# Rescheduling the tail of the graph kernel: the own-feature products, the late group's leaky pieces and the degree counts

A Trainium2 kernel in raw Bass, reviewed for correctness before it was run.

## The reference

~~~python
import numpy as np
import jax
import jax.numpy as jnp
def _softmax(x, axis=-1):
    return jax.nn.softmax(x, axis=axis)
def _gelu(x):
    return jax.nn.gelu(x, approximate=True)
def _silu(x):
    return jax.nn.silu(x)
def _sigmoid(x):
    return jax.nn.sigmoid(x)
def _layernorm(x, axis=-1, eps=1e-05):
    m = jnp.mean(x, axis=axis, keepdims=True)
    v = jnp.var(x, axis=axis, keepdims=True)
    return (x - m) / jnp.sqrt(v + eps)
def _scatter_add(tgt, idx, src, axis=0):
    return tgt.at[idx].add(src)
def _segment_sum(src, seg, n):
    return jax.ops.segment_sum(src, seg, n)
kernel_name = 'mk_gnn_preln_d1_gnn_r32_7c4d70'
def setup_inputs(seed: int=0):
    np.random.seed(seed)
    _w = jnp.asarray
    def _rec_inputs():
        import jax
        import jax.numpy as jnp
        _gk = jax.random.key(seed)
        x = -0.000202 + 1 * jax.random.normal(jax.random.fold_in(_gk, 1), (3125, 128), jnp.float32)
        _s = jax.random.randint(jax.random.fold_in(_gk, 2), (50000,), 0, 3125, jnp.int32)
        _d = jax.random.randint(jax.random.fold_in(_gk, 3), (50000,), 0, 3125, jnp.int32)
        _loop = jnp.arange(3125, dtype=jnp.int32)
        src = jnp.concatenate([_s, _d, _loop])
        dst = jnp.concatenate([_d, _s, _loop])
        _o = jnp.argsort(dst, stable=True)
        src = src[_o]
        dst = dst[_o]
        edge_attr_3 = -3.57403e-05 + 0.999761 * jax.random.normal(jax.random.fold_in(_gk, 12), (103125, 3), jnp.float32)
        return (x, src, dst, edge_attr_3)
    x, src, dst, edge_attr_3 = _rec_inputs()
    def _L0_gnn_setup():
        import jax, jax.numpy as jnp
        import numpy as np
        N_NODES = 50000
        N_EDGES = 50000
        IN_FEAT = 128
        INTER_DIM = 128
        OUT_FEAT = 128
        EDGE_DIM = 3
        LEAKY_SLOPE = 0.01
        key = jax.random.key(seed)
        k = jax.random.split(key, 7)
        h = jax.random.normal(k[0], (N_NODES, IN_FEAT), dtype=jnp.float32)
        edge_w = jax.random.normal(k[1], (N_EDGES, EDGE_DIM), dtype=jnp.float32)
        W1 = jax.random.normal(k[2], (INTER_DIM, IN_FEAT + EDGE_DIM), dtype=jnp.float32) * 0.1
        W2 = jax.random.normal(k[3], (OUT_FEAT, IN_FEAT + INTER_DIM), dtype=jnp.float32) * 0.1
        b2 = jax.random.normal(k[4], (OUT_FEAT,), dtype=jnp.float32) * 0.01
        src = jax.random.randint(k[5], (N_EDGES,), 0, N_NODES, dtype=jnp.int64) if jax.config.jax_enable_x64 else jax.random.randint(k[5], (N_EDGES,), 0, N_NODES, dtype=jnp.int32)
        dst = jax.random.randint(k[6], (N_EDGES,), 0, N_NODES, dtype=src.dtype)
        return {'h': h, 'edge_w': edge_w, 'W1': W1, 'W2': W2, 'b2': b2, 'src': src, 'dst': dst}
    _L0_gnn_all = _L0_gnn_setup()
    _L0_gnn_in = {k: v for k, v in _L0_gnn_all.items() if k in ('W1', 'W2', 'b2')}
    del _L0_gnn_all
    return {'x': x, 'src': src, 'dst': dst, 'edge_attr_3': edge_attr_3, 'L0_gnn_W1': _L0_gnn_in['W1'], 'L0_gnn_W2': _L0_gnn_in['W2'], 'L0_gnn_b2': _L0_gnn_in['b2']}
def reference(x, src, dst, edge_attr_3, L0_gnn_W1, L0_gnn_W2, L0_gnn_b2):
    import jax
    import jax.numpy as jnp
    def _L0_gnn_ref(h, edge_w, W1, W2, b2, src, dst):
        import jax, jax.numpy as jnp
        import numpy as np
        N_NODES = 50000
        N_EDGES = 50000
        IN_FEAT = 128
        INTER_DIM = 128
        OUT_FEAT = 128
        EDGE_DIM = 3
        LEAKY_SLOPE = 0.01
        n_nodes = h.shape[0]
        m = jnp.concatenate([h[src], edge_w], axis=1)
        t = jax.nn.leaky_relu(m @ W1.T, negative_slope=LEAKY_SLOPE)
        s = jax.ops.segment_sum(t, dst, num_segments=n_nodes)
        deg = jax.ops.segment_sum(jnp.ones((dst.shape[0],), dtype=h.dtype), dst, num_segments=n_nodes)
        h_N = s / jnp.maximum(deg, 1.0)[:, None]
        h_total = jnp.concatenate([h, h_N], axis=1)
        return jax.nn.relu(h_total @ W2.T + b2)
    h = jnp.maximum(_layernorm(x, axis=-1), 0.0)
    x = x + _L0_gnn_ref(h, edge_attr_3, L0_gnn_W1, L0_gnn_W2, L0_gnn_b2, src, dst)
    return x
_drawn_inputs = setup_inputs
def setup_inputs(seed=0):
    import zlib
    import numpy as np
    out = dict(_drawn_inputs(seed))
    spreads = {}
    factors = {'edge_attr_3': 4.252, 'L0_gnn_b2': 8.0}
    for name, (base, spread) in spreads.items():
        noise = np.random.default_rng([zlib.crc32(name.encode()), seed]).standard_normal(out[name].shape)
        drawn = base * np.exp(spread * noise) if base else spread * noise
        out[name] = jnp.asarray(drawn.astype(out[name].dtype))
    for name, factor in factors.items():
        out[name] = (out[name] * factor).astype(out[name].dtype)
    return out
~~~

## The kernel before

This version passed the check below.

Parts that the change does not touch are left out, as marked.

~~~python
import numpy as np
P = 128
NODES, EDGES, EDIM = 3125, 103125, 3
F = 128
SLOPE, EPS = 0.01, 1e-5
TPG = 7
GROUP = TPG * P
GROUPS = -(-EDGES // GROUP)
DMA_TILES = TPG - 1
LAST_TILES = -(-(EDGES - (GROUPS - 1) * GROUP) // P)
assert LAST_TILES < TPG
LAST_STAGED = GROUPS + 1
KE = TPG * EDIM
PAIRS = ((0, 0), (0, 1), (0, 2), (1, 0), (1, 1), (2, 0))
KS = len(PAIRS) * KE
assert KS <= P
LOOPED = 2 * ((GROUPS - 5) // 2)
LATE, LAST = GROUPS - 2, GROUPS - 1
LATE_CUT = 4
LATE_PIECES = ((0, LATE_CUT), (LATE_CUT, TPG))
assert LATE_CUT * F == 512
TILES = -(-NODES // P)
FULL = NODES // P
REST = NODES - FULL * P
TPC = 5
CHUNKS = TILES // TPC
NPAD = TILES * P
WIN = 64
SHIFT = 6
assert NPAD >= NODES + 1 + WIN - 1
BANK = 512
SLOT_CREDIT = 2
def build(nc, x, src_cols, src_last, dst_cols, dst_rows, edge_rows, split_signs, w1a, w1b_rows, w2a, w2b, b2, proj, src_narrow, out):
# ... lines 34 to 37 left out
    ALU, ACT, AX = mybir.AluOpType, mybir.ActivationFunctionType, mybir.AxisListType
    ds = bass.ds
    with ExitStack() as ctx:
        def sb(name, shape, dt=fp32):
            return ctx.enter_context(nc.sbuf_tensor(name, shape, dt))
        def sem(name):
            return ctx.enter_context(nc.semaphore(name))
# ... lines 45 to 81 left out
        ones_b = sb("ones_b", [P, P], bf16)
        sums = sb("sums", [F, 2, NPAD])
        last_i = sb("last_i", [GROUPS, P], i32)
        last_n = sb("last_n", [GROUPS, P], i16)
        src_all = sb("src_all", [P, 2, P], i16)
        node_of = sb("node_of", [P, TILES, P], i16)
        hot_t = sb("hot_t", [P, 2, TILES, P], bf16)
        p_parts = sb("p_parts", [P, TILES, 3, F], bf16)
        degree = sb("degree", [P, TILES])
        inv_degree = sb("inv_degree", [P, TILES])
        p_rest = norm
        res = norm
        def upper(a):
            return a.bitcast(bf16).rearrange("p (f h) -> p f h", h=2)[:, :, 1]
        ps = ctx.enter_context(nc.psum_tensor("ps", [P, 8, BANK], fp32))
        flat = ps[:, :, :].rearrange("p b c -> p (b c)")
        edge_ps = flat[:, 0:DMA_TILES * F]
        last_ps = [ps[:, 2, 0:F], ps[:, 3, 0:F]]
        sum_ps = [flat[:, 4 * BANK:4 * BANK + 2 * WIN], flat[:, 5 * BANK:5 * BANK + 2 * WIN]]
        sum_x = flat[:, 4 * BANK + 2 * P:4 * BANK + 2 * P + 2 * WIN]
        late_x = [flat[:, b * BANK + 3 * P:b * BANK + 3 * P + WIN] for b in (4, 5)]
        low_ps = flat[:, 6 * BANK:6 * BANK + TPG * F]
        count_ps = [ps[:, n, 0:WIN] for n in range(2)]
        count_x = [ps[:, n, WIN:2 * WIN] for n in range(2)]
        degree_cols = ps[:, 1, 4 * WIN:4 * WIN + TILES]
        wide = [flat[:, 2 * b * BANK:2 * b * BANK + TPC * P] for b in range(4)]
        x_in = [sem(f"x_in{c}") for c in range(CHUNKS)]
        rest_zero = sem("rest_zero")
        early, consts = sem("early"), sem("consts")
        w1_in, w2_in, b2_in = sem("w1_in"), sem("w2_in"), sem("b2_in")
        signs_in, w1b_in = sem("signs_in"), sem("w1b_in")
        w_resting, w_ready = sem("w_resting"), sem("w_ready")
        e_resting, split_ready = sem("e_resting"), sem("split_ready")
        src_in, dst_in, dstg_in = sem("src_in"), sem("dst_in"), sem("dstg_in")
        stats_done, mv_done, std_done, rstd_done = sem("stats_done"), sem("mv_done"), sem("std_done"), sem("rstd_done")
        norm_done, turned, h_done = sem("norm_done"), sem("turned"), sem("h_done")
        proj_ps, proj_sb, proj_out = sem("proj_ps"), sem("proj_sb"), sem("proj_out")
        u_ps, u_done, u_biased = sem("u_ps"), sem("u_done"), sem("u_biased")
        span_done, dif_done, trips_done, meta_in, dstf_done = (
            sem("span_done"), sem("dif_done"), sem("trips_done"), sem("meta_in"), sem("dstf_done"))
        narrow_in, narrowed, narrow_out = sem("narrow_in"), sem("narrowed"), sem("narrow_out")
        parts0, parts1, parts2 = sem("parts0"), sem("parts1"), sem("parts2")
        staged = sem("staged")
        pool_tick = sem("pool_tick")
        late_gathered = sem("late_gathered")
        gathered = [sem("gathered0"), sem("gathered1")]
        edge_in = [sem("edge_in0"), sem("edge_in1")]
        src_all_in = [sem("src_all_in0"), sem("src_all_in1")]
        edge_done, filled, picked, last_filled, hott_ready = (
            sem("edge_done"), sem("filled"), sem("picked"), sem("last_filled"), sem("hott_ready"))
        low_done, t_ready, rest_ready, parts_ready, hot_ready = (
            sem("low_done"), sem("t_ready"), sem("rest_ready"), sem("parts_ready"), sem("hot_ready"))
        sums_ready, summed = sem("sums_ready"), sem("summed")
        counts_ready, counted, all_counted = sem("counts_ready"), sem("counted"), sem("all_counted")
        xhot_ready, xsums_ready, xsummed = sem("xhot_ready"), sem("xsums_ready"), sem("xsummed")
        degree_ps, degree_done, inv_done = sem("degree_ps"), sem("degree_done"), sem("inv_done")
        fin_ps, fin_mean, fin_sum, fin_relu, out_done = sem("fin_ps"), sem("fin_mean"), sem("fin_sum"), sem("fin_relu"), sem("out_done")
        U_STEPS = -(-TILES // 4)
        U_BEFORE = 2
        U_EARLY = 2
        U_MIDDLE = 3
        OUT_TILES = BANK // F
        OUT_STEPS = -(-TILES // OUT_TILES)
        assert OUT_STEPS == 7
        def out_tiles(n):
            return n * OUT_TILES, min((n + 1) * OUT_TILES, TILES)
        def out_ps(n):
            lo, hi = out_tiles(n)
            return ps[:, n, 0:(hi - lo) * F].rearrange("p (t f) -> p t f", f=F)
        def on_pool(n):
            return n in (0, 2)
        POOL_RESTS = 4
        rest1 = [sem(f"rest1_{c}") for c in range(CHUNKS)]
        def take_first_part(engine, c):
            tiles = slice(c * TPC, (c + 1) * TPC)
            engine.tensor_tensor(p_rest[:, tiles, :], p_sb[:, tiles, :], p_parts[:, tiles, 0, :], ALU.subtract).then_inc(rest1[c], 1)
        fin_done = [sem(f"fin_done{n}") for n in range(OUT_STEPS)]
        block = ctx.enter_context(nc.Block())
        proj_rows = proj.rearrange("(t p) f -> p t f", p=P)
        out_rows = out[0:FULL * P, :].rearrange("(t p) f -> p t f", p=P)
        x_rows = x[0:FULL * P, :].rearrange("(t p) f -> p t f", p=P)
        @block.sync
        def _(sp):
            for c in range(CHUNKS):
                t1 = min((c + 1) * TPC, FULL)
                sp.dma_start(x_sb[:, c * TPC:t1, :], x_rows[:, c * TPC:t1, :]).then_inc(x_in[c], 16)
            sp.wait_ge(rest_zero, 1)
            sp.dma_start(x_sb[0:REST, FULL, :], x[FULL * P:NODES, :]).then_inc(x_in[CHUNKS - 1], 16)
            sp.dma_start(last_i[:, :], src_last).then_inc(narrow_in, 16)
            sp.dma_start(signs[:, :], split_signs).then_inc(signs_in, 16)
            sp.dma_start(w_raw[:, :], w1b_rows).then_inc(w1b_in, 16)
            sp.dma_start(src_sb[:, :], src_cols).then_inc(src_in, 16)
            for s in range(2):
                sp.dma_start(e_raw[:, s, :], edge_rows[s]).then_inc(edge_in[s], 16)
            sp.dma_start(dst_g[:, :], dst_rows).then_inc(dstg_in, 16)
            sp.dma_start(dst_i[:, :], dst_cols).then_inc(dst_in, 16)
            sp.wait_ge(narrowed, 1)
            sp.dma_start(src_narrow, last_n[:, :]).then_inc(narrow_out, 16)
            sp.wait_ge(narrow_out, 16)
            def load_sources(g, s):
                sp.dma_start(src_all[:, s, :], src_narrow[ds(g, 1), :].to_broadcast([P, P])).then_inc(src_all_in[s], 16)
            load_sources(0, 0)
            load_sources(1, 1)
            for c in range(CHUNKS):
                sp.wait_ge(proj_sb, c + 1)
                sp.dma_start(proj_rows[:, c * TPC:(c + 1) * TPC, :], p_sb[:, c * TPC:(c + 1) * TPC, :]).then_inc(proj_out, 16)
            def load_edges(g, s):
                sp.wait_ge(split_ready, g - 1)
                sp.dma_start(e_raw[:, s, :], edge_rows[ds(g, 1)].rearrange("a k e -> (a k) e")).then_inc(edge_in[s], 16)
            def next_sources(g, s):
                sp.wait_ge(hott_ready, g - 1)
                load_sources(g, s)
            for g in (2, 3):
                load_edges(g, g % 2)
            next_sources(2, 0)
            load_edges(4, 0)
            next_sources(3, 1)
            with sp.Fori(1, LOOPED // 2 + 1) as i:
                for s in (1, 0):
                    load_edges(i * 2 + 4 - s, s)
                    next_sources(i * 2 + 3 - s, 1 - s)
            for g in range(LOOPED + 1, LATE - 2):
                load_edges(g + 4, g % 2)
                next_sources(g + 3, (g + 1) % 2)
            for n in (1, 0, 3, 4, 2, 5, 6):
                sp.wait_ge(fin_done[n], 1)
                lo, hi = out_tiles(n)
                if lo < FULL:
                    sp.dma_start(out_rows[:, lo:min(hi, FULL), :], res[:, lo:min(hi, FULL), :]).then_inc(out_done, 16)
            sp.dma_start(out[FULL * P:NODES, :], res[0:REST, FULL, :]).then_inc(out_done, 16)
            sp.wait_ge(out_done, 16 * (-(-FULL // OUT_TILES) + 1))
        @block.gpsimd
        def _(pool):
# ... lines 215 to 248 left out
            for g in range(LOOPED, LAST):
                gather(g, g % 2, late=g == LATE)
            gather(LAST, LAST % 2, LAST_TILES)
            pool.wait_ge(b2_in, 16)
            for n in range(OUT_STEPS):
                lo, hi = out_tiles(n)
                pool.wait_ge(u_done, n + 1)
                nc.gpsimd.tensor_tensor(u_sb[:, lo:hi, :], u_sb[:, lo:hi, :],
                                        b2_all[:, :].unsqueeze(1).to_broadcast([P, hi - lo, F]), ALU.add).then_inc(u_biased, 1)
            for n in range(OUT_STEPS):
                if on_pool(n):
# ... lines 260 to 265 left out
        def _(act):
# ... lines 267 to 286 left out
            for c in range(CHUNKS):
# ... lines 288 to 295 left out
                nc.scalar.copy(p_parts[:, tiles, 0, :], projected).then_inc(parts0, 1)
            def keep_u(n):
                k = min(4, TILES - 4 * n)
                act.wait_ge(u_ps, n + 1)
                nc.scalar.copy(u_sb[:, 4 * n:4 * n + k, :], ps[:, 2 + n % 2, 0:k * P].rearrange("p (t f) -> p t f", t=k)).then_inc(u_done, 1)
            def fill(g, s):
                act.wait_ge(edge_done, g + 1)
                nc.scalar.copy(ring[:, s, 0:DMA_TILES, :].rearrange("p t f -> p (t f)"), edge_ps).then_inc(filled, 1)
            def fill_last(g, s):
                act.wait_ge(picked, g + 1)
                nc.scalar.copy(ring[:, s, DMA_TILES, :], last_ps[s]).then_inc(last_filled, 1)
            def low(g, s, uses):
                act.wait_ge(last_filled, g + 1)
                act.wait_ge(gathered[s], uses * 16 * DMA_TILES)
                if not (isinstance(g, int) and g == 0):
                    act.wait_ge(t_ready, g)
                nc.scalar.mul(low_ps, ring[:, s].rearrange("p t f -> p (t f)"), SLOPE).then_inc(low_done, 1)
            def late_low(n):
                s, (lo, hi) = LATE % 2, LATE_PIECES[n]
                if n == 0:
                    act.wait_ge(late_gathered, 16 * LATE_CUT)
                else:
                    act.wait_ge(last_filled, LATE + 1)
                    act.wait_ge(gathered[s], LATE // 2 * 16 * DMA_TILES + 16 * (DMA_TILES - LATE_CUT))
                act.wait_ge(t_ready, LATE)
                nc.scalar.mul(low_ps[:, lo * F:hi * F], ring[:, s, lo:hi].rearrange("p t f -> p (t f)"), SLOPE).then_inc(low_done, 1)
            def last_low(g, s, uses):
                act.wait_ge(gathered[s], (uses - 1) * 16 * DMA_TILES + 16 * LAST_TILES)
                act.wait_ge(t_ready, g)
                nc.scalar.mul(low_ps[:, 0:LAST_TILES * F], ring[:, s, 0:LAST_TILES].rearrange("p t f -> p (t f)"),
                              SLOPE).then_inc(low_done, 1)
            def refill(g, s):
                act.wait_ge(t_ready, g - 1)
                fill(g, s)
            fill(0, 0)
            for c in range(CHUNKS):
                second_part(c)
            fill(1, 1)
            fill_last(0, 0)
            act.wait_ge(parts0, CHUNKS)
            low(0, 0, 1)
            act.wait_ge(trips_done, 2)
            act.dma_start(meta[:, :, :], trips[:, :]).then_inc(meta_in, 16)
            refill(2, 0)
            fill_last(1, 1)
            with act.Fori(0, LOOPED // 2) as i:
                low(i * 2 + 1, 1, i + 1)
                refill(i * 2 + 3, 1)
                fill_last(i * 2 + 2, 0)
                low(i * 2 + 2, 0, i + 2)
                refill(i * 2 + 4, 0)
                fill_last(i * 2 + 3, 1)
            for g in range(LOOPED + 1, LATE):
                low(g, g % 2, g // 2 + 1)
                if g + 1 == LATE:
                    fill_last(g + 1, (g + 1) % 2)
                refill(g + 2, g % 2)
                if g + 1 < LATE:
                    fill_last(g + 1, (g + 1) % 2)
            for n in range(U_BEFORE):
                keep_u(n)
            for n in range(len(LATE_PIECES)):
                late_low(n)
            for n in range(U_BEFORE, U_STEPS):
                keep_u(n)
            last_low(LAST, LAST % 2, LAST // 2 + 1)
            act.wait_ge(inv_done, 1)
            for n in range(OUT_STEPS):
                act.wait_ge(fin_ps, n + 1)
                for t in range(*out_tiles(n)):
                    part = out_ps(n)[:, t % OUT_TILES, :]
                    nc.scalar.mul(part, part, inv_degree[:, t:t + 1]).then_inc(fin_mean, 1)
        @block.vector
        def _(dve):
            def normalize(c):
                tiles = slice(c * TPC, (c + 1) * TPC)
                dve.wait_ge(std_done, c + 1)
                nc.vector.reciprocal(rstd[:, tiles], std[:, tiles]).then_inc(rstd_done, 1)
                dve.wait_ge(rstd_done, c + 1)
                for t in range(c * TPC, (c + 1) * TPC):
                    nc.vector.tensor_scalar(norm[:, t, :], x_sb[:, t, :], mv[:, t, 0:1], rstd[:, t:t + 1],
                                            ALU.subtract, ALU.mult).then_inc(norm_done, 1)
            for c in range(CHUNKS):
                dve.wait_ge(x_in[c], 32 if c == CHUNKS - 1 else 16)
                for t in range(c * TPC, (c + 1) * TPC):
                    nc.vector.bn_stats(stats[:, t, :], x_sb[:, t, :]).then_inc(stats_done, 1)
                dve.wait_ge(stats_done, (c + 1) * TPC)
                for t in range(c * TPC, (c + 1) * TPC):
                    last = nc.vector.bn_aggr(mv[:, t, :], stats[:, t, :])
                last.then_inc(mv_done, 1)
                if c >= 1:
                    normalize(c - 1)
                if c == 1:
                    dve.wait_ge(narrow_in, 16)
                    nc.vector.tensor_copy(last_n[:, :], last_i[:, :]).then_inc(narrowed, 1)
            normalize(CHUNKS - 1)
            def stage(g, s):
                nc.vector.tensor_copy(idx[:, s, :], src_sb[:, ds(g * TPG, TPG)]).then_inc(staged, 1)
            def split_w(step):
                before, after, done = ((w_raw, w_rest, w_resting), (w_rest, w_split, w_ready))[step]
                if step > 0:
                    dve.wait_ge(w_resting, 1)
                nc.vector.scalar_tensor_tensor(after[:, :], upper(before[:, :]), signs[:, 2 + step:3 + step], before[:, :],
                                               ALU.mult, ALU.add).then_inc(done, 1)
            def split_edges(g, s, uses, step):
                if step == 0:
                    dve.wait_ge(edge_in[s], uses * 16)
                    before, after, done = e_raw, e_rest, e_resting
                else:
                    dve.wait_ge(e_resting, g + 1)
                    before, after, done = e_rest, e_split, split_ready
                nc.vector.scalar_tensor_tensor(after[:, s, :], upper(before[:, s, :]), signs[:, step:step + 1], before[:, s, :],
                                               ALU.mult, ALU.add).then_inc(done, 1)
            dve.wait_ge(signs_in, 16)
            dve.wait_ge(w1b_in, 16)
            split_w(0)
            split_edges(0, 0, 1, 0)
            split_w(1)
            split_edges(0, 0, 1, 1)
            dve.wait_ge(src_in, 16)
            stage(0, 0)
            stage(1, 1)
            def rest_part(c):
                dve.wait_ge(turned, c + 1)
                dve.wait_ge(proj_sb, c + 1)
                dve.wait_ge(parts0, c + 1)
                take_first_part(nc.vector, c)
# ... lines 423 to 466 left out
            at_reg = dve.alloc_register("at_reg")
            def leaky_parts(low_count, s, lo=0, hi=TPG, between=lambda step: None):
                msgs, whole, rest, least = (
                    a[:, s, lo:hi].rearrange("p t f -> p (t f)") for a in (ring, t_sb, t_rest, t_low))
                dve.wait_ge(low_done, low_count)
                nc.vector.tensor_tensor(whole, msgs, low_ps[:, lo * F:hi * F], ALU.max).then_inc(t_ready, 1)
                between(0)
                dve.wait_ge(t_ready, low_count)
# ... lines 475 to 489 left out
                        dve.wait_ge(summed, added)
                        dve.wait_ge(xsums_ready, extras)
                        add(at).then_inc(xsummed, 1)
                        dve.wait_ge(xsummed, extras)
            def least_node(g):
                return dve.value_load(meta[0:1, ds(g, 1), 0], min_val=0, max_val=NODES)
            def prepare_next(g, s, uses, sources=True):
                following = least_node(g + 1)
                one_hot(hot[:, 1 - s], g + 1, following).then_inc(hot_ready, 1)
                dve.reg_mov(base_reg, following)
                if sources:
                    dve.wait_ge(picked, g + 2)
                    one_hot_sources(g + 3, 1 - s, uses)
            def group(g, s, uses, full=True):
                base = dve.snap(base_reg, min_val=0, max_val=NODES)
                more = windows_beyond(g)
                dve.wait_ge(sums_ready, g + SLOT_CREDIT - 1)
                def between(step):
                    if step == 0:
                        stage(g + 2, s)
                        if full:
                            dve.wait_ge(edge_done, g + 3)
                    if full:
                        split_edges(g + 4, s, uses[1], step)
                leaky_parts(g + 1, s, between=between)
                dve.wait_ge(sums_ready, g + SLOT_CREDIT)
                dve.wait_ge(summed, g + SLOT_CREDIT - 1)
                accumulate(sum_ps[1 - s], dve.snap(prev_reg, min_val=0, max_val=NODES)).then_inc(summed, 1)
                extra_windows(g, base, more, g + SLOT_CREDIT, lambda at: accumulate(sum_x, at))
                dve.reg_mov(prev_reg, base)
                prepare_next(g, s, uses[0], full)
            def before_parts(step):
                if step == 0:
                    stage(2, 0)
                    dve.wait_ge(picked, 1)
                    one_hot_sources(2, 0, 2)
                    dve.wait_ge(edge_done, 3)
                split_edges(4, 0, 3, step)
            leaky_parts(1, 0, between=before_parts)
            dve.wait_ge(dstf_done, 1)
            dve.wait_ge(meta_in, 16)
            dve.wait_ge(consts, 4)
            dve.sem_inc(summed, SLOT_CREDIT)
            base = least_node(0)
            one_hot(hot[:, 0], 0, base).then_inc(hot_ready, 1)
            dve.reg_mov(extra_reg, 0)
            extra_windows(0, base, windows_beyond(0), SLOT_CREDIT, lambda at: accumulate(sum_x, at))
            dve.reg_mov(prev_reg, base)
            prepare_next(0, 0, 2)
            with dve.Fori(0, LOOPED // 2) as i:
                group(i * 2 + 1, 1, (i + 3, i + 3))
                group(i * 2 + 2, 0, (i + 3, i + 4))
            ends = {g: (least_node(g), windows_beyond(g)) for g in (LATE, LAST)}
            for g in range(LOOPED + 1, LATE):
                group(g, g % 2, ((g + 3) // 2 + 1, (g + 4) // 2 + 1), full=g + 4 < GROUPS)
            dve.wait_ge(sums_ready, LATE + SLOT_CREDIT)
            dve.wait_ge(summed, LATE - 1 + SLOT_CREDIT)
            accumulate(sum_ps[LAST % 2], dve.snap(prev_reg, min_val=0, max_val=NODES)).then_inc(summed, 1)
            one_hot(hot[:, LAST % 2], LAST, ends[LAST][0]).then_inc(hot_ready, 1)
            dve.wait_ge(summed, LATE + SLOT_CREDIT)
            for n, g in enumerate((LATE, LAST)):
                dve.wait_ge(counts_ready, n + 1)
                if n > 0:
                    dve.wait_ge(counted, n)
                add_row(1, count_ps[n], ends[g][0]).then_inc(counted, 1)
                dve.wait_ge(counted, n + 1)
                extra_windows(g, *ends[g], LATE + SLOT_CREDIT, lambda at: add_row(1, count_x[n], at))
            dve.sem_inc(all_counted, 1)
            for n, (lo, hi) in enumerate(LATE_PIECES):
                leaky_parts(LATE + 1 + n, LATE % 2, lo, hi)
            leaky_parts(LAST + 2, LAST % 2, 0, LAST_TILES)
            dve.wait_ge(degree_ps, 1)
            nc.vector.tensor_scalar(degree[:, :], degree_cols, 1.0, None, ALU.max).then_inc(degree_done, 1)
            dve.wait_ge(degree_done, 1)
            nc.vector.reciprocal(inv_degree[:, :], degree[:, :]).then_inc(inv_done, 1)
            for g in (LATE, LAST):
                extra_windows(g, *ends[g], g + SLOT_CREDIT, lambda at: add_row(0, late_x[g % 2], at))
                dve.wait_ge(sums_ready, g + 1 + SLOT_CREDIT)
                dve.wait_ge(summed, g + SLOT_CREDIT)
                add_row(0, sum_ps[g % 2][:, 0:WIN], ends[g][0]).then_inc(summed, 1)
            for n in range(OUT_STEPS + 1):
                if n > 0 and not on_pool(n - 1):
                    tiles = slice(*out_tiles(n - 1))
                    dve.wait_ge(fin_sum, n)
                    nc.vector.scalar_tensor_tensor(res[:, tiles, :], u_sb[:, tiles, :], 0.0, x_sb[:, tiles, :],
                                                   ALU.max, ALU.add).then_inc(fin_done[n - 1], 1)
                if n < OUT_STEPS:
                    whole = u_sb[:, slice(*out_tiles(n)), :]
                    dve.wait_ge(fin_mean, min((n + 1) * OUT_TILES, TILES))
                    dve.wait_ge(u_biased, n + 1)
                    nc.vector.tensor_tensor(whole, out_ps(n), whole, ALU.add).then_inc(fin_sum, 1)
        @block.tensor
        def _(pe):
            def turn(c):
                if c >= 2:
                    pe.wait_ge(h_done, c - 1)
                for j in range(TPC):
                    t = c * TPC + j
                    pe.wait_ge(norm_done, t + 1)
                    last = nc.tensor.transpose(wide[c % 2][:, j * P:(j + 1) * P], norm[:, t, :], ident[:, :])
                last.then_inc(turned, 1)
            pe.wait_ge(early, 3)
            turn(0)
            pe.wait_ge(w1_in, 16)
            for c in range(CHUNKS):
                if c + 1 < CHUNKS:
                    turn(c + 1)
                pe.wait_ge(h_done, c + 1)
                if c >= 2:
                    pe.wait_ge(proj_sb, c - 1)
                    pe.wait_ge(parts0, c - 1)
                for j in range(TPC):
                    t = c * TPC + j
                    last = nc.tensor.matmul(wide[2 + c % 2][:, j * P:(j + 1) * P], h_t[:, t * P:(t + 1) * P], w1a_sb[:, :],
                                            start=True, stop=True)
                last.then_inc(proj_ps, 1)
            def edge_part(s, whole=True):
                attributes, diag = upper(e_split[:, s, :]), upper(w_split[:, :])
                if whole:
                    nc.tensor.matmul(last_ps[s], attributes, diag[:, DMA_TILES * F:TPG * F], start=True, stop=False)
                for lo, hi in ((0, BANK), (BANK, DMA_TILES * F)):
                    last = nc.tensor.matmul(edge_ps[:, lo:hi], attributes, diag[:, lo:hi], start=True, stop=True)
                last.then_inc(edge_done, 1)
            def pick(s, arriving=False):
                for part in range(3):
                    if arriving:
                        pe.wait_ge((parts0, parts1, parts2)[part], CHUNKS)
                    for c in range(TILES):
                        last = nc.tensor.matmul(last_ps[s], hot_t[:, s, c, :], p_parts[:, c, part, :],
                                                start=False, stop=(c == TILES - 1 and part == 2))
                last.then_inc(picked, 1)
            def own_part(n):
                if n >= 2:
                    pe.wait_ge(u_done, n - 1)
                for j in range(min(4, TILES - 4 * n)):
                    t = 4 * n + j
# ... lines 626 to 645 left out
            pe.wait_ge(consts, 3)
            def message_sums(dst, s, one_hots, lo=0, hi=TPG, tiles=TPG):
                for t in range(lo, hi):
                    parts = (upper(t_sb[:, s, t, :]), upper(t_rest[:, s, t, :]), t_low[:, s, t, :])
                    for n, part in enumerate(parts):
                        last = nc.tensor.matmul(dst[:, 0:WIN], part, one_hots[:, t, :],
                                                start=(t == 0 and n == 0), stop=(t == tiles - 1 and n == 2))
                return last
            def edge_counts(dst, one_hots, tiles=TPG):
                for t in range(tiles):
                    last = nc.tensor.matmul(dst, ones_b[:, :], one_hots[:, t, :], start=(t == 0), stop=(t == tiles - 1))
                return last
            def both(dst, s, one_hots):
                message_sums(dst, s, one_hots)
                return edge_counts(dst[:, WIN:2 * WIN], one_hots)
            extra_reg = pe.alloc_register("pe_extra_reg")
            pe.reg_mov(extra_reg, 0)
            def windows_beyond(g):
                return pe.value_load(meta[0:1, ds(g, 1), 1], min_val=0, max_val=NODES >> SHIFT)
            def extra_windows(more, products):
                with pe.If(more > 0):
                    with pe.Fori(0, more):
                        pe.reg_add(extra_reg, extra_reg, 1)
                        extras = pe.snap(extra_reg)
                        pe.wait_ge(xhot_ready, extras)
                        products().then_inc(xsums_ready, 1)
            def group(g, s):
                more = windows_beyond(g)
                pe.wait_ge(summed, g + SLOT_CREDIT - 1)
                pe.wait_ge(hot_ready, g + 1)
                pe.wait_ge(parts_ready, g + 1)
                both(sum_ps[s], s, hot[:, s]).then_inc(sums_ready, 1)
                extra_windows(more, lambda: both(sum_x, s, hot_x))
            def next_edges(g, s, whole=True):
                pe.wait_ge(filled, g)
                if whole:
                    pe.wait_ge(last_filled, g - 1)
                pe.wait_ge(split_ready, g + 1)
                edge_part(s, whole)
            def next_pick(g, s):
                pe.wait_ge(hott_ready, g + 1)
                pick(s)
            next_edges(3, 1)
            next_pick(2, 0)
            group(0, 0)
            with pe.Fori(0, LOOPED // 2) as i:
                for s in (1, 0):
                    next_edges(i * 2 + 5 - s, 1 - s)
                    next_pick(i * 2 + 4 - s, s)
                    group(i * 2 + 2 - s, s)
            more = {g: windows_beyond(g) for g in (LATE, LAST)}
            for g in range(LOOPED + 1, LATE - 1):
                next_edges(g + 3, (g + 1) % 2, whole=g + 3 < LAST)
                next_pick(g + 2, g % 2)
                group(g, g % 2)
            pe.wait_ge(last_filled, LAST)
            pe.wait_ge(w2_in, 32)
            for n in range(U_EARLY):
                own_part(n)
            group(LATE - 1, LAST % 2)
            for n in range(U_EARLY, U_MIDDLE):
                own_part(n)
            pe.wait_ge(filled, GROUPS)
            for n, (g, tiles) in enumerate(((LATE, TPG), (LAST, LAST_TILES))):
                pe.wait_ge(hot_ready, g + 1)
                edge_counts(count_ps[n], hot[:, g % 2], tiles).then_inc(counts_ready, 1)
                extra_windows(more[g], lambda: edge_counts(count_x[n], hot_x, tiles))
            for n in range(U_MIDDLE, U_STEPS):
                own_part(n)
            pe.wait_ge(all_counted, 1)
            for t in range(TILES):
                last = nc.tensor.transpose(degree_cols[:, t:t + 1], sums[0:1, 1, t * P:(t + 1) * P], ident[0:1, 0:1])
            last.then_inc(degree_ps, 1)
            steps = 0
            for g, pieces in ((LATE, LATE_PIECES), (LAST, ((0, LAST_TILES),))):
                s, tiles = g % 2, pieces[-1][1]
                for lo, hi in pieces:
                    steps += 1
                    pe.wait_ge(parts_ready, LATE + steps)
                    last = message_sums(sum_ps[s], s, hot[:, s], lo, hi, tiles)
                last.then_inc(sums_ready, 1)
                extra_windows(more[g], lambda: message_sums(late_x[s], s, hot_x, 0, tiles, tiles))
            pe.wait_ge(summed, GROUPS + SLOT_CREDIT)
            pe.wait_ge(inv_done, 1)
            for n in range(OUT_STEPS):
                for t in range(*out_tiles(n)):
                    last = nc.tensor.matmul(out_ps(n)[:, t % OUT_TILES, :], sums[:, 0, t * P:(t + 1) * P], w2b_sb[:, :],
                                            start=True, stop=True)
                last.then_inc(fin_ps, 1)
def kernel(x, src, dst, edge_attr_3, L0_gnn_W1, L0_gnn_W2, L0_gnn_b2):
    import concourse.bacc as bacc
    from concourse import mybir
    from concourse.bass_utils import run_bass_kernel_spmd
    x, src, dst, edge = (np.asarray(a) for a in (x, src, dst, edge_attr_3))
    w1, w2, b2 = (np.asarray(a) for a in (L0_gnn_W1, L0_gnn_W2, L0_gnn_b2))
    src_pad = np.zeros((LAST_STAGED + 1) * GROUP, src.dtype)
    src_pad[:EDGES] = src
    dst_pad = np.full(GROUPS * GROUP, NODES, dst.dtype)
    dst_pad[:EDGES] = dst
    edge_pad = np.zeros((GROUPS * GROUP, EDIM), edge.dtype)
    edge_pad[:EDGES] = edge
    edge_rows = edge_pad.reshape(GROUPS, TPG, P, EDIM).transpose(0, 1, 3, 2).reshape(GROUPS, KE, P)
    w1b_rows = np.zeros((KE, TPG * F), w1.dtype)
    for t in range(TPG):
        w1b_rows[t * EDIM:(t + 1) * EDIM, t * F:(t + 1) * F] = w1[:, F:].T
    signs = np.zeros((KS, 4), np.float32)
    for n, (e, w) in enumerate(PAIRS):
        signs[n * KE:(n + 1) * KE] = [-(e > 0), -(e > 1), -(w > 0), -(w > 1)]
    arrays = {
        "x": x,
        "src_cols": np.ascontiguousarray(src_pad.reshape(-1, P).T),
        "src_last": np.ascontiguousarray(src_pad[:GROUPS * GROUP].reshape(GROUPS, TPG, P)[:, TPG - 1]),
        "dst_cols": np.ascontiguousarray(dst_pad.reshape(-1, P).T),
        "dst_rows": dst_pad.reshape(GROUPS, GROUP),
        "edge_rows": np.tile(edge_rows, (1, len(PAIRS), 1)),
        "split_signs": signs,
        "w1a": np.ascontiguousarray(w1[:, :F].T),
        "w1b_rows": np.tile(w1b_rows, (len(PAIRS), 1)),
        "w2a": np.ascontiguousarray(w2[:, :F].T),
        "w2b": np.ascontiguousarray(w2[:, F:].T),
        "b2": b2.reshape(1, F),
    }
    nc = bacc.Bacc("TRN2", target_bir_lowering=False, num_devices=1)
    args = [nc.dram_tensor(k, a.shape, mybir.dt.from_np(a.dtype), kind="ExternalInput").ap() for k, a in arrays.items()]
    proj = nc.dram_tensor("proj", (NPAD, F), mybir.dt.float32, kind="Internal").ap()
    src_narrow = nc.dram_tensor("src_narrow", (GROUPS, P), mybir.dt.int16, kind="Internal").ap()
    out = nc.dram_tensor("out", (NODES, F), mybir.dt.float32, kind="ExternalOutput").ap()
    build(nc, *args, proj, src_narrow, out)
    result = run_bass_kernel_spmd(nc, [arrays], core_ids=[0])
    return result.results[0]["out"]
~~~

## The change

The change shortens the tail after the last full groups by reordering independent work on three engines. The vector engine takes the first piece of the late group's leaky step before the degree counts, so the scalar engine can scale the last group's messages sooner. The last two steps of the own-feature product move behind the final message sums on the tensor engine and behind `last_low` on the scalar engine. A wait on `u_done` before the third output step protects the two PSUM banks that those steps still use.

~~~diff
--- before.py
+++ after.py
@@ -138,8 +138,9 @@
         fin_ps, fin_mean, fin_sum, fin_relu, out_done = sem("fin_ps"), sem("fin_mean"), sem("fin_sum"), sem("fin_relu"), sem("out_done")
         U_STEPS = -(-TILES // 4)
         U_BEFORE = 2
         U_EARLY = 2
+        U_AFTER = 5
         U_MIDDLE = 3
         OUT_TILES = BANK // F
         OUT_STEPS = -(-TILES // OUT_TILES)
         assert OUT_STEPS == 7
@@ -355,11 +356,13 @@
             for n in range(U_BEFORE):
                 keep_u(n)
             for n in range(len(LATE_PIECES)):
                 late_low(n)
-            for n in range(U_BEFORE, U_STEPS):
+            for n in range(U_BEFORE, U_AFTER):
                 keep_u(n)
             last_low(LAST, LAST % 2, LAST // 2 + 1)
+            for n in range(U_AFTER, U_STEPS):
+                keep_u(n)
             act.wait_ge(inv_done, 1)
             for n in range(OUT_STEPS):
                 act.wait_ge(fin_ps, n + 1)
                 for t in range(*out_tiles(n)):
@@ -546,18 +549,18 @@
             dve.wait_ge(summed, LATE - 1 + SLOT_CREDIT)
             accumulate(sum_ps[LAST % 2], dve.snap(prev_reg, min_val=0, max_val=NODES)).then_inc(summed, 1)
             one_hot(hot[:, LAST % 2], LAST, ends[LAST][0]).then_inc(hot_ready, 1)
             dve.wait_ge(summed, LATE + SLOT_CREDIT)
+            leaky_parts(LATE + 1, LATE % 2, *LATE_PIECES[0])
             for n, g in enumerate((LATE, LAST)):
                 dve.wait_ge(counts_ready, n + 1)
                 if n > 0:
                     dve.wait_ge(counted, n)
                 add_row(1, count_ps[n], ends[g][0]).then_inc(counted, 1)
                 dve.wait_ge(counted, n + 1)
                 extra_windows(g, *ends[g], LATE + SLOT_CREDIT, lambda at: add_row(1, count_x[n], at))
             dve.sem_inc(all_counted, 1)
-            for n, (lo, hi) in enumerate(LATE_PIECES):
-                leaky_parts(LATE + 1 + n, LATE % 2, lo, hi)
+            leaky_parts(LATE + 2, LATE % 2, *LATE_PIECES[1])
             leaky_parts(LAST + 2, LAST % 2, 0, LAST_TILES)
             dve.wait_ge(degree_ps, 1)
             nc.vector.tensor_scalar(degree[:, :], degree_cols, 1.0, None, ALU.max).then_inc(degree_done, 1)
             dve.wait_ge(degree_done, 1)
@@ -709,9 +712,9 @@
             for n, (g, tiles) in enumerate(((LATE, TPG), (LAST, LAST_TILES))):
                 pe.wait_ge(hot_ready, g + 1)
                 edge_counts(count_ps[n], hot[:, g % 2], tiles).then_inc(counts_ready, 1)
                 extra_windows(more[g], lambda: edge_counts(count_x[n], hot_x, tiles))
-            for n in range(U_MIDDLE, U_STEPS):
+            for n in range(U_MIDDLE, U_AFTER):
                 own_part(n)
             pe.wait_ge(all_counted, 1)
             for t in range(TILES):
                 last = nc.tensor.transpose(degree_cols[:, t:t + 1], sums[0:1, 1, t * P:(t + 1) * P], ident[0:1, 0:1])
@@ -724,11 +727,15 @@
                     pe.wait_ge(parts_ready, LATE + steps)
                     last = message_sums(sum_ps[s], s, hot[:, s], lo, hi, tiles)
                 last.then_inc(sums_ready, 1)
                 extra_windows(more[g], lambda: message_sums(late_x[s], s, hot_x, 0, tiles, tiles))
+            for n in range(U_AFTER, U_STEPS):
+                own_part(n)
             pe.wait_ge(summed, GROUPS + SLOT_CREDIT)
             pe.wait_ge(inv_done, 1)
             for n in range(OUT_STEPS):
+                if n == 2:
+                    pe.wait_ge(u_done, U_STEPS)
                 for t in range(*out_tiles(n)):
                     last = nc.tensor.matmul(out_ps(n)[:, t % OUT_TILES, :], sums[:, 0, t * P:(t + 1) * P], w2b_sb[:, :],
                                             start=True, stop=True)
                 last.then_inc(fin_ps, 1)
~~~

## The check

The check is the build for the chip, then a run in the instruction-level simulator with its race detector on. The run must end, and the outputs must be finite and agree with the reference within bounds. The ways it can end:

A. it passes
B. a data race: two accesses to the same memory (SBUF, PSUM or DRAM) that nothing orders, a PSUM bank conflict among them
C. a semaphore race: a wait that different increments can meet, or an increment or clear that is not ordered with a wait and can change what the wait sees
D. deadlock or hang: instructions wait on each other for ever, whether the build finds the cycle, the simulator stops, or the run times out
E. NaN or inf turns up in an output or on the way
F. wrong values: finite, but they differ from the reference by more than the check allows
G. a read of memory that was never written or still holds another tile's data, or an access out of bounds
H. the build refuses the kernel: no space, an operand or instruction that the hardware rules do not allow, or a check of the builder such as low-precision accumulation
I. the chip stops the program with an error

## The review, before the run

The sizes are GROUPS=116, LATE=114, LAST=115, LAST_TILES=1, TILES=25, U_STEPS=OUT_STEPS=7 and SLOT_CREDIT=2. `own_part` steps 0–4 keep their place before `all_counted`; steps 5 and 6 move.

**Output banks against late own parts (least trusted).**
- `keep_u(n)` reads bank `2 + n % 2`, so step 5 uses bank 3 and step 6 uses bank 2. `out_ps(2)` and `out_ps(3)` overwrite exactly these banks.
- PE now runs `pe.wait_ge(u_done, U_STEPS)` at n == 2. The value 7 arrives only when `keep_u(6)` completes, so both reads are over.
- Output steps 0 and 1 touch banks 0 and 1. Their earlier readers are closed by `filled`, `all_counted` and `inv_done`.
- `own_part(5)` waits for `u_done` 4, so `keep_u(3)` has left bank 3. `own_part(6)` waits for 5, so `keep_u(4)` has left bank 2.
- The message sums run in banks 4 and 5, so the moved steps disturb no open accumulation group.

**Deadlock.**
- ACT now runs keep_u 0–1, late_low 0–1, keep_u 2–4, last_low, keep_u 5–6, then waits for `inv_done`.
- `keep_u(4)` needs `u_ps` 5, and PE issues `own_part(4)` before it waits for `all_counted`.
- DVE's early piece needs `low_done` 115. That comes from `late_low(0)`, behind keep_u 0–1 (`own_part` 0–1, issued before `group(LATE - 1)`), `late_gathered` 64 and `t_ready` 114. None of these depends on the counts.
- PE's counts need `hot_ready` 116, which DVE raises before the early piece.
- `last_low` needs `t_ready` 115, raised by that piece. The last leaky step needs `low_done` 117, raised by `last_low` ahead of keep_u 5–6.
- PE's last sums wait for `parts_ready` 117 and then reach `own_part(5)`, which releases `keep_u(5)`. No cycle exists.
- Pool's bias loop waits for `u_done` up to 7 after all gathers are issued, and keep_u 5–6 need nothing from that loop.

**The moved leaky piece.**
- It overwrites tiles 0–3 of `t_sb`, `t_rest` and `t_low` in slot 0, last read by PE for group 112.
- DVE has already passed `dve.wait_ge(sums_ready, LATE + SLOT_CREDIT)`, meaning groups 0–113 are summed. Extra windows of 112 and 113 are closed by the `xsums_ready` waits inside `group`.
- The counts read `hot`, `hot_x` and `ones_b`, none of which the leaky step writes.
- The ring tiles it reads are ordered by `late_gathered`, then ACT, then `low_done`.

**low_ps.**
- Piece 0 is bank 6 and piece 1 is bank 7, because `LATE_CUT * F == 512`.
- `last_low` writes bank 6 only after `t_ready` 115, so piece 0's max has finished. DVE may then read bank 7 for piece 1 without a bank conflict.

**Counts of increments.**
- `low_done` and `t_ready` each run 114 + 2 + 1 = 117. The three calls use 115, 116 and 117, as before.
- `u_ps` and `u_done` each reach 7, with one engine raising each.
- Extra windows keep the same order on both engines: counts LATE, counts LAST, sums LATE, sums LAST.

**Degree path.** `all_counted` still follows the waits on `counted` and `xsummed`. The transposes into bank 1 follow it, and `inv_done` gates output step 1.

**u_sb and bias.** Pool adds the bias to a step only after its `u_done`, and DVE waits for `u_biased`. `res` shares memory with `norm`, but it is first written after `fin_sum`, behind all own parts.

**Numerics and build.** The same operations run on the same operands, and each accumulation keeps its order. No new tile, dtype or operand form appears, and `U_AFTER` is defined before use.

The remaining doubt is the omitted tail of `own_part` and the allocations. An alias of `h_t` with a buffer written late would matter, but steps 0–4 already read `h_t` near the end of the run.

Chances: A 93%, B 3%, C 1%, D 1%, E 0.3%, F 1%, G 0.3%, H 0.3%, I 0.1%.

Forecast: A

## The result

The version passed the check.

## An earlier try

An earlier version of this change failed with a data race:

~~~text
PsumBankConflict: PSUM bank conflict (core 0): Activation READ(ps) and the earlier PE WRITE(ps) both use PSUM bank 2, partitions 0-31, and nothing orders them: the earlier instruction is PE instruction #12305 and engine Activation is only synchronized with PE instructions through #12296. Two engines may not access one 2048-byte PSUM bank within the same 32-partition quadrant at the same time, reads included and whether or not their bytes overlap (here partitions 0-127 on PE and 0-127 on Activation): the bank is one single-ported RAM per partition and the hardware does not arbitrate. On trn2 the NEFF runs to completion and NRT reports TRAINIUM_NC_ERROR_TYPE_PSUM_COLLISION (NRT_EXEC_COMPLETED_WITH_ERR, code 1004), a colliding read can return corrupted data and a colliding Activation or DVE write is mostly dropped; measured for every pairing of a PE write, an Activation read or write and a DVE read or write in one block, clean across quadrants and across banks. Order the two with a semaphore wait, or put them on different banks. (neuron-cc's scheduler fences such pairs, in a pass concourse does not run; Tile serializes the accesses to each PSUM bank.)
[cut]
~~~

From that version to this one:

~~~diff
--- before.py
+++ after.py
@@ -727,18 +727,20 @@
                     pe.wait_ge(parts_ready, LATE + steps)
                     last = message_sums(sum_ps[s], s, hot[:, s], lo, hi, tiles)
                 last.then_inc(sums_ready, 1)
                 extra_windows(more[g], lambda: message_sums(late_x[s], s, hot_x, 0, tiles, tiles))
             for n in range(U_AFTER, U_STEPS):
                 own_part(n)
             pe.wait_ge(summed, GROUPS + SLOT_CREDIT)
             pe.wait_ge(inv_done, 1)
             for n in range(OUT_STEPS):
+                if n == 2:
+                    pe.wait_ge(u_done, U_STEPS)
                 for t in range(*out_tiles(n)):
                     last = nc.tensor.matmul(out_ps(n)[:, t % OUT_TILES, :], sums[:, 0, t * P:(t + 1) * P], w2b_sb[:, :],
                                             start=True, stop=True)
                 last.then_inc(fin_ps, 1)
 def kernel(x, src, dst, edge_attr_3, L0_gnn_W1, L0_gnn_W2, L0_gnn_b2):
     import concourse.bacc as bacc
     from concourse import mybir
     from concourse.bass_utils import run_bass_kernel_spmd
     x, src, dst, edge = (np.asarray(a) for a in (x, src, dst, edge_attr_3))
~~~

## Which parts matter

Each of these was run through the same check:

- the change without its part at lines 359 to 362 (from `for n in range(U_BEFORE, U_STEPS):`) of the kernel before: deadlocked ("DeadlockException: Deadlock detected! / simulate(): machine quiescent with 24 timeline(s) still parked — deadlock: /   core 0 I-138: parked on SemWait { wait: SyncWait { sync_type: semaphore, id: 185, ant_name: Some("fin_done1"), wait_mode: sem_ge_imm, wait_value: Some(1), wait_reg: None }, receive_overhead_ns: 0 }")
- the change without its part at lines 728 to 731 (from `pe.wait_ge(summed, GROUPS + SLOT_CREDIT)`) of the kernel before: deadlocked ("DeadlockException: Deadlock detected! / simulate(): machine quiescent with 13 timeline(s) still parked — deadlock: /   core 0 I-138: parked on SemWait { wait: SyncWait { sync_type: semaphore, id: 185, ant_name: Some("fin_done1"), wait_mode: sem_ge_imm, wait_value: Some(1), wait_reg: None }, receive_overhead_ns: 0 }")

## Why

The change moves steps 5 and 6 of the own-feature product past two points that used to come after them: the final message sums on PE and `last_low` on ACT. It must restore the bank order and avoid closing a wait cycle.

**Banks 2 and 3.** `keep_u(n)` reads bank `2 + n % 2`, so step 5 uses bank 3 and step 6 uses bank 2. `out_ps(2)` and `out_ps(3)` write the same banks. In the kernel before, ACT ran every `keep_u` ahead of `last_low`. DVE raises `inv_done` only after `leaky_parts(LAST + 2, ...)` has seen `low_done` 117, which `last_low` raises. So `pe.wait_ge(inv_done, 1)` also proved that all `keep_u` reads were over, without naming them.

Now keep_u 5 and 6 come after `last_low`, and `inv_done` proves nothing about them. The waits inside `own_part` show PE only `u_done` 5, through step 6's `pe.wait_ge(u_done, n - 1)`. The new `pe.wait_ge(u_done, U_STEPS)` at n == 2 asks for 7, which only the completed `keep_u(6)` gives. Steps 0 and 1 use banks 0 and 1 and can run before it.

The earlier try decides this point. Its diff to the passing version adds only that wait, and it failed with a bank 2 conflict between an ACT read and a PE write. The report says PE instruction #12305, with ACT synchronized through #12296. If #12296 ends `own_part(6)`, each output matmul takes one number and waits take none, then steps 0 and 1 fill the next eight numbers. #12305 is then the first matmul of step 2, which writes bank 2. The numbering rule is not printed, but the bank and the fix agree with this. A wait for 6, or the wait moved to n == 3, should leave `keep_u(6)` open against bank 2 (not run).

**ACT order around `last_low`.** The run without the ACT part deadlocked. In that version ACT places keep_u 5 ahead of `last_low`. PE places the last message sums ahead of `own_part(5)`. DVE runs `leaky_parts(LAST + 2, ...)` before the steps that follow it.
- ACT waits in keep_u 5 for `u_ps` 6, which `own_part(5)` would raise.
- PE, ahead of that step, waits for the last leaky step: for its parts or, if the late group has an extra window, for that window's one-hots.
- DVE waits for `low_done` 117, which `last_low` would raise.

Of the 24 parked timelines the printed excerpt names one, I-138 on `fin_done1`, a wait that SP makes; the cycle is read from the code. In the passing version `last_low` precedes keep_u 5, so the cycle is open.

**The run without the PE part.** It removes both the second `own_part` loop and the new wait. `u_ps` then stops at 5 while ACT waits for 6 in keep_u 5. This is a missing increment, not a cycle, and it says nothing about the wait alone.

**The moved leaky piece.** It follows the last `hot_ready` increment, so PE can begin the counts while DVE waits for `low_done` 115. `late_low(0)`, which raises 115, sits behind no `keep_u` but 0 and 1, and `own_part` 0 and 1 are issued before `group(LATE - 1)`. `dve.wait_ge(sums_ready, LATE + SLOT_CREDIT)` already covers PE's reads of the message slot through group 113.

**`low_ps`.** `last_low` writes bank 6 after `t_ready` 115, raised by piece 0's max. Piece 1 reads bank 7, since `LATE_CUT * F == 512`.

**Not settled.** No run isolates the moved leaky piece. Whether the late groups need extra windows on this input is not shown, and no timing is shown.

## On a chip

The pass does not show how the chip behaves or whether the tail got faster, and no chip run is shown. The Trainium skill's PSUM page says colliding accesses raise an error and can return wrong data rather than stall. The order by `u_done` and the other semaphores rests on the code and on the simulator's race check.

## The review in hindsight

The forecast was right. The deciding step was the first one: it mapped `keep_u` 5 and 6 to banks 3 and 2, matched these with `out_ps(3)` and `out_ps(2)`, and found that `pe.wait_ge(u_done, U_STEPS)` covers both reads. The earlier try, which lacked that wait, failed on bank 2.

The deadlock section also held. "raised by `last_low` ahead of keep_u 5–6" names the order whose removal deadlocked.

One gap is real but did not affect the result. The review did not say why the wait became necessary. Before the change, `low_done` 117 followed every `keep_u`, so `inv_done` ordered the reads by implication. Comparing the two positions of `last_low` in the diff shows that link being cut, and explains why `inv_done`, which still closes bank 1, no longer closes banks 2 and 3.

## What to carry to other kernels

When work moves past an instruction that raises a semaphore, list every later access that relied on that semaphore, directly or through a chain of other waits, to prove the moved work was done. For each PSUM bank that the moved work still uses, check that a wait that proves its last reader done, directly or through a chain of other waits, comes before the bank is written again; the earlier try had no such wait and ended in a bank conflict. When a producer moves later on one engine, check that its consumer does not stand ahead of work on its own engine that the producer now waits for, directly or through a third engine; if it does, the in-order streams can lock, as in the run without the ACT part.
